# Attention score bias terms folded into the projected keys, with the set-up of the folded constants spread over ScalarE and VectorE

A Trainium2 kernel in raw Bass, reviewed for correctness before it was run.

## The reference

~~~python
import numpy as np
import jax
import jax.numpy as jnp
def _softmax(x, axis=-1):
    return jax.nn.softmax(x, axis=axis)
def _gelu(x):
    return jax.nn.gelu(x, approximate=True)
def _silu(x):
    return jax.nn.silu(x)
def _sigmoid(x):
    return jax.nn.sigmoid(x)
def _layernorm(x, axis=-1, eps=1e-05):
    m = jnp.mean(x, axis=axis, keepdims=True)
    v = jnp.var(x, axis=axis, keepdims=True)
    return (x - m) / jnp.sqrt(v + eps)
def _scatter_add(tgt, idx, src, axis=0):
    return tgt.at[idx].add(src)
def _segment_sum(src, seg, n):
    return jax.ops.segment_sum(src, seg, n)
kernel_name = 'mk_xattn_ffn_d1_seqx_r4_22b2cf'
def setup_inputs(seed: int=0):
    np.random.seed(seed)
    _w = jnp.asarray
    def _rec_inputs():
        import jax
        import jax.numpy as jnp
        _rk = jax.random.key(seed)
        x = 7.22e-05 + 1 * jax.random.normal(jax.random.fold_in(_rk, 1), (16, 256, 256), jnp.float32)
        _lenS = 256 - jax.random.randint(jax.random.fold_in(_rk, 7), (16,), 0, max(1, 256 // 4) + 1, jnp.int32)
        _lenS2 = 120 - jax.random.randint(jax.random.fold_in(_rk, 8), (16,), 0, max(1, 120 // 4) + 1, jnp.int32)
        _ctx_1024P = jax.random.normal(jax.random.fold_in(_rk, 11), (16, 16, 256), jnp.float32)
        _ctx_1024c = jax.random.dirichlet(jax.random.fold_in(_rk, 511), 0.3 * jnp.ones((16,), jnp.float32), (16, 120))
        _ctx_1024t = jnp.einsum('bsk,bkd->bsd', _ctx_1024c, _ctx_1024P)
        _ctx_1024t = _ctx_1024t * jax.lax.rsqrt(jnp.mean(jnp.square(_ctx_1024t)) + 1e-12) * 0.953939
        ctx_1024 = 4.13588e-05 + 0.999923 * (_ctx_1024t + 0.3 * jax.random.normal(jax.random.fold_in(_rk, 611), (16, 120, 256), jnp.float32))
        return (x, ctx_1024)
    x, ctx_1024 = _rec_inputs()
    def _L0_xattn_setup():
        import jax, jax.numpy as jnp
        import numpy as np
        import math
        B, SQ, SK, D = (4, 512, 512, 256)
        key = jax.random.key(seed)
        ks = jax.random.split(key, 9)
        s = 1.0 / math.sqrt(D)
        return {'q': jax.random.normal(ks[0], (B, SQ, D), jnp.float32), 'k': jax.random.normal(ks[1], (B, SK, D), jnp.float32), 'v': jax.random.normal(ks[2], (B, SK, D), jnp.float32), 'Wq': jax.random.normal(ks[3], (D, D), jnp.float32) * s, 'bq': jax.random.normal(ks[4], (D,), jnp.float32) * s, 'Wk': jax.random.normal(ks[5], (D, D), jnp.float32) * s, 'bk': jax.random.normal(ks[6], (D,), jnp.float32) * s, 'Wv': jax.random.normal(ks[7], (D, D), jnp.float32) * s, 'bv': jax.random.normal(ks[8], (D,), jnp.float32) * s}
    _L0_xattn_all = _L0_xattn_setup()
    _L0_xattn_in = {k: v for k, v in _L0_xattn_all.items() if k in ('Wq', 'bq', 'Wk', 'bk', 'Wv', 'bv')}
    del _L0_xattn_all
    def _L0_ffn_setup():
        import jax, jax.numpy as jnp
        import numpy as np
        E = 8
        TOP_K = 2
        H = 256
        F = 1024
        LN_EPS = 1e-12
        key = jax.random.key(seed)
        ks = jax.random.split(key, 9)
        s = lambda k, shape, scale: jax.random.normal(k, shape, dtype=jnp.float32) * scale
        return {'hidden_states': s(ks[0], (4, 512, H), 1.0), 'Wr': s(ks[1], (E, H), 0.02), 'br': jnp.zeros((E,), jnp.float32), 'W1': s(ks[2], (E, F, H), 0.02), 'b1': jnp.zeros((E, F), jnp.float32), 'W2': s(ks[3], (E, H, F), 0.02), 'b2': jnp.zeros((E, H), jnp.float32), 'ln_w': jnp.ones((H,), jnp.float32), 'ln_b': jnp.zeros((H,), jnp.float32)}
    _L0_ffn_all = _L0_ffn_setup()
    _L0_ffn_in = {k: v for k, v in _L0_ffn_all.items() if k in ('Wr', 'br', 'W1', 'b1', 'W2', 'b2', 'ln_w', 'ln_b')}
    del _L0_ffn_all
    return {'x': x, 'ctx_1024': ctx_1024, 'L0_xattn_Wq': _L0_xattn_in['Wq'], 'L0_xattn_bq': _L0_xattn_in['bq'], 'L0_xattn_Wk': _L0_xattn_in['Wk'], 'L0_xattn_bk': _L0_xattn_in['bk'], 'L0_xattn_Wv': _L0_xattn_in['Wv'], 'L0_xattn_bv': _L0_xattn_in['bv'], 'L0_ffn_Wr': _L0_ffn_in['Wr'], 'L0_ffn_br': _L0_ffn_in['br'], 'L0_ffn_W1': _L0_ffn_in['W1'], 'L0_ffn_b1': _L0_ffn_in['b1'], 'L0_ffn_W2': _L0_ffn_in['W2'], 'L0_ffn_b2': _L0_ffn_in['b2'], 'L0_ffn_ln_w': _L0_ffn_in['ln_w'], 'L0_ffn_ln_b': _L0_ffn_in['ln_b']}
def reference(x, ctx_1024, L0_xattn_Wq, L0_xattn_bq, L0_xattn_Wk, L0_xattn_bk, L0_xattn_Wv, L0_xattn_bv, L0_ffn_Wr, L0_ffn_br, L0_ffn_W1, L0_ffn_b1, L0_ffn_W2, L0_ffn_b2, L0_ffn_ln_w, L0_ffn_ln_b):
    import jax
    import jax.numpy as jnp
    def _L0_xattn_ref(q, k, v, Wq, bq, Wk, bk, Wv, bv):
        import jax, jax.numpy as jnp
        import numpy as np
        import math
        B, SQ, SK, D = (4, 512, 512, 256)
        qp = jnp.einsum('bsd,ed->bse', q, Wq) + bq
        kp = jnp.einsum('bsd,ed->bse', k, Wk) + bk
        vp = jnp.einsum('bsd,ed->bse', v, Wv) + bv
        scale = 1.0 / jnp.sqrt(jnp.asarray(kp.shape[-1], qp.dtype))
        scores = jnp.einsum('bqd,bkd->bqk', qp, kp) * scale
        attn = jax.nn.softmax(scores, axis=-1)
        return jnp.einsum('bqk,bkd->bqd', attn, vp)
    def _L0_ffn_ref(hidden_states, Wr, br, W1, b1, W2, b2, ln_w, ln_b):
        import jax, jax.numpy as jnp
        import numpy as np
        E = 8
        TOP_K = 2
        H = 256
        F = 1024
        LN_EPS = 1e-12
        bsz, seqlen, h = hidden_states.shape
        x = hidden_states.reshape(-1, h)
        logits = x @ Wr.T + br
        topk_vals, topk_idx = jax.lax.top_k(logits, TOP_K)
        topk_w = jax.nn.softmax(topk_vals, axis=-1)
        out = jnp.zeros_like(x)
        for e in range(E):
            cw = jnp.sum(topk_w * (topk_idx == e), axis=-1)
            y = jax.nn.gelu(x @ W1[e].T + b1[e], approximate=False) @ W2[e].T + b2[e]
            out = out + cw[:, None] * y
        z = out + x
        mu = jnp.mean(z, axis=-1, keepdims=True)
        var = jnp.mean(jnp.square(z - mu), axis=-1, keepdims=True)
        z = (z - mu) * jax.lax.rsqrt(var + LN_EPS) * ln_w + ln_b
        return z.reshape(bsz, seqlen, h)
    x = x + _L0_xattn_ref(_layernorm(x, axis=-1), ctx_1024, ctx_1024, L0_xattn_Wq, L0_xattn_bq, L0_xattn_Wk, L0_xattn_bk, L0_xattn_Wv, L0_xattn_bv)
    x = x + _L0_ffn_ref(_layernorm(x, axis=-1), L0_ffn_Wr, L0_ffn_br, L0_ffn_W1, L0_ffn_b1, L0_ffn_W2, L0_ffn_b2, L0_ffn_ln_w, L0_ffn_ln_b)
    return x
_drawn_inputs = setup_inputs
def setup_inputs(seed=0):
    import zlib
    import numpy as np
    out = dict(_drawn_inputs(seed))
    spreads = {'L0_ffn_br': (0.0, 0.1),
     'L0_ffn_b1': (0.0, 0.676),
     'L0_ffn_b2': (0.0, 0.1),
     'L0_ffn_ln_w': (1.0, 0.2),
     'L0_ffn_ln_b': (0.0, 0.1)}
    factors = {'L0_xattn_bq': 4.64, 'L0_xattn_bk': 8.0}
    for name, (base, spread) in spreads.items():
        noise = np.random.default_rng([zlib.crc32(name.encode()), seed]).standard_normal(out[name].shape)
        drawn = base * np.exp(spread * noise) if base else spread * noise
        out[name] = jnp.asarray(drawn.astype(out[name].dtype))
    for name, factor in factors.items():
        out[name] = (out[name] * factor).astype(out[name].dtype)
    return out
~~~

## The kernel before

This version passed the check below.

Parts that the change does not touch are left out, as marked.

~~~python
from contextlib import ExitStack
import concourse.bass as bass
from concourse import mybir
F32 = mybir.dt.float32
F16 = mybir.dt.float16
BF16 = mybir.dt.bfloat16
I32 = mybir.dt.int32
U32 = mybir.dt.uint32
ALU = mybir.AluOpType
ACT = mybir.ActivationFunctionType
AX = mybir.AxisListType
P = 128
EPS_LN = 1e-5
EPS_FFN = 1e-12
W_SCALE = 64.0
def at_least(eng, sem, n):
    if not (isinstance(n, int) and n <= 0):
        eng.wait_ge(sem, n)
def alone(eng, sem, n, tally):
    if not (isinstance(n, int) and n <= 0):
        eng.wait_ge(sem, n)
        eng.sem_inc(tally, 1)
def build(nc, x, ctx_in, Wq, bq, Wk, bk, Wv, bv, Wr, br, W1, b1, W2, b2, ln_w, ln_b, out):
    NB, SQ, D = x.shape
    SK = ctx_in.shape[1]
    E, FF, _ = W1.shape
    KD = D // P
    KF = FF // P
    TJ = SQ // P
    NT = NB * TJ
    TOK = NB * SQ
    TOPK = 2
    TB = 2
    BT = TB * P
    BLOCKS = TOPK * TOK // BT + E - 1
    PER_EXPERT = TOK // BT
    TABLE = E * PER_EXPERT + E
    UNITS = TABLE * TB
    SCALE = float(D) ** -0.5
    assert KD == 2 and TJ == 2 and NB == 2 * E and BLOCKS % 2 == 1 and SK <= P
    slot_table = nc.dram_tensor("slot_table", (UNITS * P, 2), I32).ap()
    tokens_dram = nc.dram_tensor("tokens_dram", (TOK, D), F32).ap()
    expert_rows = nc.dram_tensor("expert_rows", (TOPK * TOK + UNITS * P, D), F32).ap()
# ... lines 44 to 52 left out
    with ExitStack() as stack:
        def sb(name, shape, dt=F32):
            return stack.enter_context(nc.sbuf_tensor(name, shape, dt))
        def sem(name):
            return stack.enter_context(nc.semaphore(name))
        def sem2(name):
            return [sem(f"{name}{i}") for i in range(2)]
        WE = KF * D
# ... lines 61 to 64 left out
        x1 = sb("x1", [P, NB, TJ, D])
        ident = sb("ident", [P, P])
        ones = sb("ones", [P, P])
        before = sb("before", [P, P], BF16)
        ones_bf = sb("ones_bf", [P, P], BF16)
        iota8 = sb("iota8", [P, E])
        slot0 = sb("slot0", [P, E])
        minus_half = sb("minus_half", [P, 2, TJ])
        ids = sb("ids", [P, NT * TOPK, 2], I32)
        mt = sb("mt", [P, KD, D])
        wv_ext = sb("wv_ext", [P, KD, D + 1])
        wrt = sb("wrt", [P, KD, E])
        g_col = sb("g_col", [P, KD])
        ident_c = sb("ident_c", [P, P])
        bv_bc = sb("bv_bc", [P, D])
        br_bc = sb("br_bc", [P, E])
        b1t = sb("b1t", [P, E * KF])
        stage = [sb(f"stage{i}", [P, KF * D]) for i in range(2)]
        late_lo = w2lo[:, (E - 2) * WE:].bitcast(F32)
        late_hi = w2hi[:, (E - 2) * WE:].bitcast(F32)
        wqkv = late_lo[:, 0:3 * KD * D].rearrange("p (w k d) -> p w k d", w=3, k=KD)
        wr_in = late_hi[0:E, 0:D]
        b1_in = late_hi[0:E * KF, D:D + P]
        bqk = sb("bqk", [P, 2, KD])
        bq_rep = late_hi[:, 512:512 + KD * P].rearrange("p (k q) -> p k q", k=KD)
        c_col = sb("c_col", [P, 1])
        PADS = -(-UNITS // P)
        pad_rows = [late_hi[:, 1024 + 2 * P * i:1024 + 2 * P * (i + 1)].bitcast(I32).rearrange("p (q c) -> p q c", c=2)
# ... lines 93 to 101 left out
        xn2 = [sb(f"xn2_{i}", [P, TJ, D]) for i in range(2)]
        xnt = sb("xnt", [P, KD, SQ])
        work = sb("work", [P, KD * SQ + 2 * KD * SK + 2 * D + 2 * SK + TJ * SK + TJ * P])
        cut = [0]
        def piece(rows, cols):
            cut[0] += cols
            return work[0:rows, cut[0] - cols:cut[0]]
        xn2t = piece(P, KD * SQ).rearrange("p (k q) -> p k q", k=KD)
        ctxt = piece(P, KD * SK).rearrange("p (k s) -> p k s", k=KD)
        kt = piece(P, KD * SK).rearrange("p (k s) -> p k s", k=KD)
        v_sb = [piece(SK, D) for i in range(2)]
        s_diag = [piece(SK, SK) for i in range(2)]
        top = sb("top", [P, TJ])
        neg = sb("neg", [P, TJ])
        probs = piece(P, TJ * SK).rearrange("p (j s) -> p j s", j=TJ)
        psum_p = sb("psum_p", [P, TJ])
        rinv = sb("rinv", [P, TJ])
        pt = piece(SK, TJ * P).rearrange("p (j q) -> p j q", j=TJ)
        lg = sb("lg", [P, TJ, E])
        mx = sb("mx", [P, TJ, E])
        ix = sb("ix", [P, TJ, E], U32)
        ixf = sb("ixf", [P, TJ, TOPK])
# ... lines 124 to 156 left out
        xg, y_sb = xn, xn2
        xparts = xnt[:, :, :].rearrange("p k q -> p (k q)").bitcast(F16).rearrange("p (i k q) -> p i k q", i=2, k=KD)
        xhi, xlo = xparts[:, 0, :, :], xparts[:, 1, :, :]
        h32 = stage[0][:, :]
# ... lines 161 to 169 left out
        o_sb = [w1lo_f[:, 12 + 2 * i:14 + 2 * i, :] for i in range(2)]
        xf_sb = [w1lo_f[:, 26 + 2 * i:28 + 2 * i, :] for i in range(2)]
        st3 = [w1lo_f[:, 18 + i, 0:TJ * 6].rearrange("p (j s) -> p j s", j=TJ) for i in range(2)]
        mv3 = [w1lo_f[:, 21 + i, 0:TJ * 2].rearrange("p (j s) -> p j s", j=TJ) for i in range(2)]
        rn3 = [w1lo_f[:, 23 + i, 0:2 * TJ].rearrange("p (r j) -> p r j", r=2) for i in range(2)]
        bank = [stack.enter_context(nc.psum_tensor(f"bank{i}", [P, 512], F32)) for i in range(8)]
        b_x = bank[0][:, :].rearrange("p (k q) -> p k q", k=KD)
        b_ctxt = bank[1][:, 0:KD * SK].rearrange("p (k s) -> p k s", k=KD)
        b_kt = bank[1][:, 256:256 + KD * SK].rearrange("p (k s) -> p k s", k=KD)
        b_v = bank[2][0:SK, 0:D + 1]
        b_s = bank[3][:, 0:TJ * SK].rearrange("p (j s) -> p j s", j=TJ)
        b_pt = bank[3][0:SK, 256:512].rearrange("p (j q) -> p j q", j=TJ)
        b_o = bank[4][:, :].rearrange("p (j d) -> p j d", j=TJ)
        b_lg = bank[5][:, 0:TJ * E].rearrange("p (j e) -> p j e", j=TJ)
        b_rank = bank[5][:, 64:64 + TJ * E].rearrange("p (j e) -> p j e", j=TJ)
        b_w = [bank[6][:, :], bank[7][:, :]]
        f_h = bank[0:4]
        f_x = bank[4][:, :].rearrange("p (k q) -> p k q", k=KD)
        f_y = [bank[5 + t][:, 0:D] for t in range(TB)]
        b_out = [bank[i][:, :].rearrange("p (j d) -> p j d", j=TJ) for i in range(2)]
        HB = len(f_h)
        consts_pool = sem("consts_pool")
        pool_self = sem("pool_self")
        proj_w_loaded = sem("proj_w_loaded")
        small_loaded = sem("small_loaded")
        late_loaded = sem("late_loaded")
        shift_loaded = sem("shift_loaded")
        shift_split = sem("shift_split")
        table_blank = sem("table_blank")
        bq_spread = sem("bq_spread")
        setup_mm = sem("setup_mm")
        setup_ev = sem("setup_ev")
        x_loaded = sem2("x_loaded")
        ctx_loaded = sem2("ctx_loaded")
        w_loaded = sem2("w_loaded")
        dve_self = sem("dve_self")
        xn_ready = sem("xn_ready")
        stats_ready = sem("stats_ready")
        rn_ready = sem("rn_ready")
        rn2_kept = sem("rn2_kept")
# ... lines 210 to 215 left out
        v_mm = sem("v_mm")
        v_ready = sem("v_ready")
        xt_mm = sem("xt_mm")
        xnt_ready = sem("xnt_ready")
        s_mm = sem("s_mm")
        max_ready = sem("max_ready")
        exp_ready = sem("exp_ready")
        pt_mm = sem("pt_mm")
# ... lines 224 to 276 left out
        N_SMALL = 6
        PEEL = 8
        GROUPS = 3
        LATE = 4
        SLOTS = (1, 3)
        ROUTED = 64
# ... lines 283 to 314 left out
        def _(sp):
            def load_rows_in(m, p):
# ... lines 317 to 319 left out
                at_least(sp, ctxt_mm, b - 1)
                sp.dma_start(ctx_sb[p][0:SK, :], ctx_v[:, bass.ds(b, 1), :].rearrange("p a d -> p (a d)")).then_inc(ctx_loaded[p], 16)
            def load_weights(m, p):
                b = 2 * m + p
# ... lines 324 to 342 left out
            for w, src in enumerate((Wq, Wk, Wv)):
                sp.dma_start(wqkv[:, w, :, :], src.rearrange("(k p) d -> p k d", p=P)).then_inc(proj_w_loaded, 16)
            with nc.allow_non_contiguous_dma(reason="two short bias columns"):
                sp.dma_start(bqk[:, 0, :], bq.rearrange("(k p) -> p k", p=P)).then_inc(small_loaded, 16)
                sp.dma_start(bqk[:, 1, :], bk.rearrange("(k p) -> p k", p=P)).then_inc(small_loaded, 16)
            sp.dma_start(wr_in, Wr).then_inc(small_loaded, 16)
            sp.dma_start(b1_in, b1.rearrange("e (c p) -> (e c) p", p=P)).then_inc(small_loaded, 16)
            sp.dma_start(bv_bc[:, :], bv.partition_broadcast(P)).then_inc(small_loaded, 16)
            sp.dma_start(br_bc[:, :], br.partition_broadcast(P)).then_inc(small_loaded, 16)
            load_rows_in(0, 0)
# ... lines 353 to 358 left out
            load_weights(0, 1)
            def step(t, u, measure, project, attend, renorm, route, publish):
                ahead = measure is not None and not (isinstance(t, int) and t < 2)
                if ahead:
# ... lines 363 to 414 left out
        def _(pool):
# ... lines 416 to 436 left out
            def then_self(ins):
                tick[0] += 1
                ins.then_inc(pool_self, 1)
                pool.wait_ge(pool_self, tick[0])
            def norm(count, mean, var, nmu, ve, half, scale, shift, eps, ready):
                nc.gpsimd.tensor_scalar(nmu, mean, -1.0, None, ALU.mult)
                nc.gpsimd.tensor_scalar(ve, var, eps, None, ALU.add).then_inc(norm_self, 1)
                pool.wait_ge(norm_self, 2 * count + 1)
                nc.gpsimd.tensor_tensor(scale, ve, half, ALU.pow).then_inc(norm_self, 1)
                pool.wait_ge(norm_self, 2 * count + 2)
                nc.gpsimd.tensor_tensor(shift, nmu, scale, ALU.mult).then_inc(ready, 1)
            def step(t, u, measure, project, attend, renorm, route, publish):
                if measure is not None or renorm is not None:
                    w = slice(0 if measure is not None else 1, 2 if renorm is not None else 1)
# ... lines 451 to 499 left out
            pool.wait_ge(blocks_ready, 1)
            pool.wait_ge(setup_ev, 5)
            for p in range(2):
                pool.wait_ge(xn2_stored[p], 16 * NB // 2)
# ... lines 504 to 525 left out
            def affine(m, p):
# ... lines 527 to 529 left out
                nc.gpsimd.tensor_tensor(zw_sb[p], zn_sb[p], lnw_bc[:, :].unsqueeze(1).to_broadcast([P, TJ, D]),
                                        ALU.mult).then_inc(zw_ready, 1)
            finish(0, 0)
            finish(0, 1)
# ... lines 534 to 545 left out
        def _(pe):
            pe.wait_ge(consts_pool, 2)
            pe.wait_ge(proj_w_loaded, 48)
            wq, wk, wv = (wqkv[:, i, :, :] for i in range(3))
            for c in range(KD):
                for k in range(KD):
                    ins = nc.tensor.matmul(bank[c][:, 0:D], wk[:, k, c * P:(c + 1) * P], wq[:, k, :],
                                           start=(k == 0), stop=(k == KD - 1))
            ins.then_inc(setup_mm, 1)
            for k in range(KD):
                for c in range(KD):
                    ins = nc.tensor.transpose(bank[2 + c][:, k * P:(k + 1) * P], wv[:, k, c * P:(c + 1) * P], ident[:, :])
            ins.then_inc(setup_mm, 1)
            pe.wait_ge(small_loaded, 16 * N_SMALL)
            for c in range(KD):
                nc.tensor.transpose(bank[4][:, c * E:(c + 1) * E], wr_in[:, c * P:(c + 1) * P], ident[0:E, 0:E])
            nc.tensor.transpose(bank[4][:, 64:64 + E * KF], b1_in, ident[0:E * KF, 0:E * KF]).then_inc(setup_mm, 1)
            pe.wait_ge(bq_spread, 1)
            for c in range(KD):
                for k in range(KD):
# ... lines 566 to 571 left out
            for k in range(KD):
                ins = nc.tensor.matmul(bank[5][:, 4:5], bq_rep[:, k, :], bqk[:, 1, k:k + 1],
                                       start=(k == 0), stop=(k == KD - 1))
            ins.then_inc(setup_mm, 2)
            pe.wait_ge(setup_ev, 5)
            def transpose_group(t, project, i):
                if group_of(t, project, i) is None:
# ... lines 579 to 583 left out
                for q in range(4):
# ... lines 585 to 588 left out
                    else:
                        col = (e % 4) * 4 * P + (k * 2 * P + c * P if second_w else c * D + k * P)
                    ins = nc.tensor.transpose(b_w[w][:, q * P:(q + 1) * P], stage[p][:, col:col + P], ident[:, :])
                ins.then_inc(w_mm, 1)
            def turned(out, src, count):
                for k in range(KD):
                    for j in range(TJ):
                        ins = nc.tensor.transpose(out[:, k, j * P:(j + 1) * P], src[:, j, k * P:(k + 1) * P], ident[:, :])
                ins.then_inc(count, 1)
            def step(t, u, measure, project, attend, renorm, route, publish):
                if attend is not None:
                    ma, pa = attend
                    a = 2 * ma + pa
                    pe.wait_ge(xnt_ready, a + 1)
                    pe.wait_ge(kt_ready, a + 1)
                    pe.wait_ge(v_ready, a + 1)
                    at_least(pe, pt_ready, a)
                    for j in range(TJ):
                        for k in range(KD):
                            nc.tensor.matmul(b_s[:, j, :], xnt[:, k, j * P:(j + 1) * P], kt[:, k, :],
                                             start=(k == 0), stop=False)
                        ins = nc.tensor.matmul(b_s[:, j, :], ones[0:SK, :], s_diag[pa], start=False, stop=True)
                    ins.then_inc(s_mm, 1)
                if project is not None:
                    m, p = project
                    b = 2 * m + p
                    pe.wait_ge(ctx_loaded[p], 16 * (m + 1))
                    at_least(pe, kt_ready, b)
                    for k in range(KD):
                        ins = nc.tensor.transpose(b_ctxt[:, k, :], ctx_sb[p][0:SK, k * P:(k + 1) * P], ident[0:SK, 0:SK])
                    ins.then_inc(ctxt_mm, 1)
                transpose_group(t, project, 0)
                if route is not None:
                    mr, pr = route
                    r = 2 * mr + pr
                    pe.wait_ge(xn2_ready, r + 1)
                    pe.wait_ge(xnt_ready, min(t - 1, NB) if isinstance(t, int) else t - 1)
                    turned(b_x, xn2[pr], x2t_mm)
                if project is not None:
                    pe.wait_ge(ctxt_ready, b + 1)
                    at_least(pe, v_ready, b)
                    for cols in (slice(0, D), slice(D, D + 1)):
                        for k in range(KD):
                            ins = nc.tensor.matmul(b_v[:, cols], ctxt[:, k, :], wv_ext[:, k, cols],
                                                   start=(k == 0), stop=(k == KD - 1))
                    ins.then_inc(v_mm, 1)
                if publish is not None:
                    mk, pk = publish
                    pe.wait_ge(chosen_ready, 2 * mk + pk + 1)
                    at_least(pe, seen_ready, 2 * mk + pk)
                    nc.tensor.matmul(b_rank[:, 0, :], before[:, :], chosen[:, 0, :], start=True, stop=False)
                    nc.tensor.matmul(b_rank[:, 0, :], ones_bf[:, :], seen[:, :], start=False, stop=True)
                    nc.tensor.matmul(b_rank[:, 1, :], before[:, :], chosen[:, 1, :], start=True, stop=False)
                    nc.tensor.matmul(b_rank[:, 1, :], ones_bf[:, :], chosen[:, 0, :], start=False, stop=False)
                    nc.tensor.matmul(b_rank[:, 1, :], ones_bf[:, :], seen[:, :], start=False, stop=True).then_inc(rank_mm, 1)
                if project is not None:
                    pe.wait_ge(xn_ready, b + 1)
                    at_least(pe, xn2t_ready, b - 2)
                    turned(b_x, xn[p], xt_mm)
                if project is not None:
                    for c in range(KD):
                        for k in range(KD):
                            ins = nc.tensor.matmul(b_kt[:, c, :], mt[:, k, c * P:(c + 1) * P], ctxt[:, k, :],
                                                   start=(k == 0), stop=(k == KD - 1))
                    ins.then_inc(k_mm, 1)
                if attend is not None:
                    pe.wait_ge(exp_ready, a + 1)
                    for j in range(TJ):
                        ins = nc.tensor.transpose(b_pt[:, j, :], probs[:, j, :], ident[:, :])
                    ins.then_inc(pt_mm, 1)
                transpose_group(t, project, 1)
# ... lines 660 to 677 left out
            pe.wait_ge(slots_ready, NB)
            nc.tensor.matmul(bank[5][:, 0:E], ones_bf[:, :], seen[:, :], start=True, stop=True).then_inc(count_mm, 1)
            late_groups(transpose_group, 0, 8)
            pe.wait_ge(blocks_ready, 1)
# ... lines 682 to 734 left out
            LAST = BLOCKS // 2 - 1
# ... lines 736 to 749 left out
            def sum_up(m, p):
                b = 2 * m + p
                at_least(pe, o_ready, b - 1)
                for j in range(TJ):
                    nc.tensor.matmul(b_out[p][:, j, :], ident[:, :], x1[:, bass.ds(b, 1), j, :].rearrange("p a d -> p (a d)"),
                                     start=True, stop=False)
                    ins = nc.tensor.matmul(b_out[p][:, j, :], ones_bf[0:3, :], lnb_parts, start=False, stop=True)
                ins.then_inc(out_mm, 1)
            sum_up(0, 0)
            sum_up(0, 1)
            with pe.Fori(1, NB // 2) as m:
                sum_up(m, 0)
                sum_up(m, 1)
        @block.scalar
        def _(act):
            act.wait_ge(setup_mm, 2)
            for c in range(KD):
                nc.scalar.copy(mt[:, c, :], bank[c][:, 0:D])
                ins = nc.scalar.copy(wv_ext[:, c, 0:D], bank[2 + c][:, 0:D])
            ins.then_inc(setup_ev, 1)
            act.wait_ge(setup_mm, 3)
            nc.scalar.copy(wrt[:, :, :], bank[4][:, 0:KD * E].rearrange("p (k e) -> p k e", k=KD))
            nc.scalar.copy(b1t[:, :], bank[4][:, 64:64 + E * KF]).then_inc(setup_ev, 1)
            act.wait_ge(setup_mm, 5)
            nc.scalar.copy(wv_ext[:, :, D], bank[5][:, 0:2])
            nc.scalar.copy(g_col[:, :], bank[5][:, 2:4])
            nc.scalar.copy(c_col[:, :], bank[5][:, 4:5]).then_inc(setup_ev, 1)
            act.wait_ge(setup_ev, 3)
            nc.scalar.activation(ident_c[:, :], ident[:, :], ACT.Identity, scale=c_col[:, 0:1]).then_inc(setup_ev, 2)
            act.wait_ge(setup_ev, 5)
            act.wait_ge(table_blank, 16 * PADS)
            def high_part(t, project, i):
                if group_of(t, project, i) is None:
                    return
                n, w, p, second_w, e, g, starts = group_of(t, project, i)
                act.wait_ge(w_mm, n + 1)
                dst = w2hi if second_w else w1hi
                nc.scalar.activation(dst[:, bass.ds(e * WE + g * 512, 512)], b_w[w], ACT.Copy,
                                     scale=W_SCALE).then_inc(whi_ready, 1)
            def normalised(out, batch, u, which, done):
                for j in range(TJ):
                    ins = nc.scalar.activation(out[:, j, :], x1[:, bass.ds(batch, 1), j, :].rearrange("p a d -> p (a d)"),
                                               ACT.Identity, bias=rn[u][:, which, 1, j:j + 1], scale=rn[u][:, which, 0, j:j + 1])
                ins.then_inc(done, 1)
            def step(t, u, measure, project, attend, renorm, route, publish):
                if project is not None:
                    m, p = project
                    b = 2 * m + p
                    act.wait_ge(ctxt_mm, b + 1)
                    nc.scalar.copy(ctxt[:, :, :], b_ctxt).then_inc(ctxt_ready, 1)
                if route is not None:
                    mr, pr = route
                    r = 2 * mr + pr
                    act.wait_ge(x2t_mm, r + 1)
                    at_least(act, lg_mm, r)
                    nc.scalar.copy(xn2t[:, :, :], b_x).then_inc(xn2t_ready, 1)
                if attend is not None:
                    ma, pa = attend
                    a = 2 * ma + pa
                    act.wait_ge(max_ready, a + 1)
                    for j in range(TJ):
                        ins = nc.scalar.activation(probs[:, j, :], b_s[:, j, :], ACT.Exp, bias=neg[:, j:j + 1],
                                                   scale=SCALE, accum_out=psum_p[:, j:j + 1])
                    ins.then_inc(exp_ready, 1)
                high_part(t, project, 0)
                if project is not None:
                    act.wait_ge(xt_mm, b + 1)
                    nc.scalar.copy(xnt[:, :, :], b_x).then_inc(xnt_ready, 1)
                if project is not None:
                    act.wait_ge(k_mm, b + 1)
                    for c in range(KD):
                        ins = nc.scalar.activation(kt[:, c, :], b_kt[:, c, :], ACT.Identity, bias=g_col[:, c:c + 1])
                    ins.then_inc(kt_ready, 1)
                if attend is not None:
                    act.wait_ge(pt_mm, a + 1)
                    nc.scalar.copy(pt[:, :, :], b_pt).then_inc(pt_ready, 1)
                high_part(t, project, 1)
                if measure is not None:
# ... lines 828 to 843 left out
            nc.scalar.activation(gexp, gexp, ACT.Exp).then_inc(gate_exp, 1)
            nc.scalar.activation(c_col[:, :], c_col[:, :], ACT.Gelu)
            late_groups(high_part, 2, 8)
            def x_high(m, p):
                j = 2 * m + p
                act.wait_ge(xg_mm, j + 1)
                at_least(act, h_mm, HB * j)
                nc.scalar.copy(xhi, f_x).then_inc(xhi_ready, 1)
            def gelu(m, p, q):
                j = 2 * m + p
# ... lines 854 to 885 left out
            def normal(m, p):
# ... lines 887 to 889 left out
                for j in range(TJ):
                    ins = nc.scalar.activation(zn_sb[p][:, j, :], z_sb[p][:, j, :], ACT.Identity,
                                               bias=rn3[p][:, 1, j:j + 1], scale=rn3[p][:, 0, j:j + 1])
                ins.then_inc(zn_ready, 1)
            def store(m, p):
# ... lines 895 to 915 left out
                store(m, p)
        @block.vector
        def _(dve):
            tick = [0]
            def chain(ins):
                tick[0] += 1
                ins.then_inc(dve_self, 1)
                dve.wait_ge(dve_self, tick[0])
            dve.wait_ge(small_loaded, 16 * N_SMALL)
            nc.vector.tensor_copy(bq_rep, bqk[:, 0, :].unsqueeze(2).to_broadcast([P, KD, P])).then_inc(bq_spread, 1)
            def low_part(t, project, i):
                if group_of(t, project, i) is None:
                    return
                n, w, p, second_w, e, g, starts = group_of(t, project, i)
                dve.wait_ge(whi_ready, n + 1)
                hi, lo = (w2hi, w2lo) if second_w else (w1hi, w1lo)
                col = bass.ds(e * WE + g * 512, 512)
                nc.vector.scalar_tensor_tensor(out=lo[:, col], in0=b_w[w], scalar=W_SCALE, in1=hi[:, col],
                                               op0=ALU.mult, op1=ALU.subtract).then_inc(wlo_ready, 1)
            def rows_of(batch, j):
                return x1[:, bass.ds(batch, 1), j, :].rearrange("p a d -> p (a d)")
            def step(t, u, measure, project, attend, renorm, route, publish):
                m, p = project or (0, 0)
                ma, pa = attend or (0, 0)
                mr, pr = route or (0, 0)
                mk, pk = publish or (0, 0)
                b, a, r, k = 2 * m + p, 2 * ma + pa, 2 * mr + pr, 2 * mk + pk
                if attend is not None:
                    dve.wait_ge(s_mm, a + 1)
                    nc.vector.tensor_reduce(top[:, :], b_s, AX.X, ALU.max).then_inc(max_self, 1)
                if attend is not None:
                    dve.wait_ge(max_self, 2 * a + 1)
                    nc.vector.tensor_scalar(neg[:, :], top[:, :], -SCALE, None, ALU.mult).then_inc(max_ready, 1)
                measured = [(w, 2 * z[0] + z[1]) for w, z in enumerate((measure, renorm)) if z is not None]
                if measured:
                    at_least(dve, rn_ready, t - 1)
                    if measure is not None:
                        alone(dve, x_loaded[measure[1]], 16 * (measure[0] + 1), tally_dve)
                    if renorm is not None:
                        alone(dve, x1_ready, t - 2, tally_dve)
                    for w, n in measured:
                        for j in range(TJ):
                            ins = nc.vector.bn_stats(st[u][:, w, j, :], rows_of(n, j))
                    ins.then_inc(stats_self, 1)
                if publish is not None:
                    dve.wait_ge(rank_mm, k + 1)
                    nc.vector.tensor_tensor(slot_e[:, :, :], b_rank, slot0[:, :].unsqueeze(1).to_broadcast([P, TJ, E]), ALU.add).then_inc(slot_self, 1)
                    dve.wait_ge(chosen_ready, k + 1)
                    nc.vector.tensor_tensor(seen[:, :], seen[:, :], chosen[:, 0, :], ALU.add).then_inc(slot_self, 1)
                if publish is not None:
                    dve.wait_ge(slot_self, 5 * k + 2)
                    nc.vector.tensor_tensor(seen[:, :], seen[:, :], chosen[:, 1, :], ALU.add).then_inc(seen_ready, 1)
                    for j in range(TJ):
                        ins = nc.vector.tensor_tensor(prod[:, j, :, :], oh[:, j, :, :],
                                                      slot_e[:, j, :].unsqueeze(1).to_broadcast([P, TOPK, E]), ALU.mult)
                        ins.then_inc(slot_self, 1)
                if measured:
# ... lines 973 to 977 left out
                if publish is not None:
                    dve.wait_ge(slot_self, 5 * k + 4)
                    nc.vector.tensor_reduce(slotf[:, :], prod[:, :, :, :].rearrange("p j k e -> p (j k) e"), AX.X, ALU.add).then_inc(slot_self, 1)
                low_part(t, project, 0)
                if publish is not None:
                    at_least(dve, published[pk], ROUTED * mk)
                    dve.wait_ge(slot_self, 5 * k + 5)
                    nc.vector.tensor_copy(slots[pk][:, :], slotf[:, :]).then_inc(slots_ready, 1)
                if project is not None:
                    dve.wait_ge(v_mm, b + 1)
                    if isinstance(b, int) and b == 0:
                        dve.wait_ge(setup_ev, 5)
                    nc.vector.tensor_tensor(v_sb[p], b_v[:, 0:D], bv_bc[0:SK, :], ALU.add)
                    nc.vector.scalar_tensor_tensor(out=s_diag[p], in0=ident[0:SK, 0:SK], scalar=b_v[:, D:D + 1],
                                                   in1=ident_c[0:SK, 0:SK], op0=ALU.mult, op1=ALU.add).then_inc(v_ready, 1)
                if attend is not None:
                    dve.wait_ge(exp_ready, a + 1)
                    nc.vector.reciprocal(rinv[:, :], psum_p[:, :]).then_inc(max_self, 1)
                if route is not None:
                    dve.wait_ge(lg_mm, r + 1)
                    nc.vector.tensor_tensor(lg[:, :, :], b_lg, br_bc[:, :].unsqueeze(1).to_broadcast([P, TJ, E]), ALU.add).then_inc(top_self, 1)
                low_part(t, project, 1)
                if route is not None:
                    alone(dve, top_self, 5 * r + 1, tally_dve)
                    for j in range(TJ):
                        ins = nc.vector.max(mx[:, j, :], lg[:, j, :])
                    ins.then_inc(top_self, 1)
                if attend is not None:
                    dve.wait_ge(o_mm, a + 1)
                    dve.wait_ge(max_self, 2 * a + 2)
                    for j in range(TJ):
                        ins = nc.vector.scalar_tensor_tensor(out=rows_of(a, j), in0=b_o[:, j, :], scalar=rinv[:, j:j + 1],
                                                             in1=rows_of(a, j), op0=ALU.mult, op1=ALU.add)
                    ins.then_inc(x1_ready, 1)
                if route is not None:
                    alone(dve, top_self, 5 * r + 2, tally_dve)
                    for j in range(TJ):
                        ins = nc.vector.max_index(ix[:, j, :], mx[:, j, :], lg[:, j, :])
                    ins.then_inc(top_self, 1)
# ... lines 1017 to 1020 left out
                if route is not None:
                    dve.wait_ge(top_self, 5 * r + 4)
                    nc.vector.tensor_tensor(oh[:, :, :, :].rearrange("p j k e -> p (j k) e"),
                                            iota8[:, :].unsqueeze(1).to_broadcast([P, TJ * TOPK, E]),
                                            ixf[:, :, :].rearrange("p j k -> p (j k)").unsqueeze(2).to_broadcast([P, TJ * TOPK, E]),
                                            ALU.is_equal).then_inc(top_self, 1)
                if route is not None:
                    dve.wait_ge(top_self, 5 * r + 5)
                    nc.vector.tensor_tensor(chosen[:, :, :], oh[:, :, 0, :], oh[:, :, 1, :], ALU.add).then_inc(chosen_ready, 1)
                low_part(t, project, 3)
            steps(dve, step, 5)
            dve.wait_ge(count_mm, 1)
            chain(nc.vector.tensor_scalar(cnt, bank[5][:, 0:E], float(BT - 1), None, ALU.add))
            chain(nc.vector.tensor_scalar(nblk_i, cnt, BT.bit_length() - 1, None, ALU.arith_shift_right))
            chain(nc.vector.tensor_copy(nblk, nblk_i))
            chain(nc.vector.tensor_copy(endb[0], nblk))
            for s, d in enumerate((1, 2, 4)):
                nc.vector.tensor_copy(endb[s + 1][:, 0:d], endb[s][:, 0:d])
                chain(nc.vector.tensor_tensor(endb[s + 1][:, d:E], endb[s][:, d:E], endb[s][:, 0:E - d], ALU.add))
            ends = endb[3].unsqueeze(1).to_broadcast([P, BLOCKS, E])
            chain(nc.vector.tensor_tensor(passed, ends, jota[:, :].unsqueeze(2).to_broadcast([P, BLOCKS, E]), ALU.is_le))
            nc.vector.tensor_reduce(eidf, passed[:, :, 0:E - 1], AX.X, ALU.add)
# ... lines 1043 to 1052 left out
            g2 = gate[:, :, :, :].rearrange("p b j k -> p (b j) k")
            nc.vector.tensor_tensor(gexp, v2[:, :, 1], v2[:, :, 0], ALU.subtract).then_inc(gate_diff, 1)
            dve.wait_ge(gate_exp, 1)
            chain(nc.vector.tensor_scalar(gsum, gexp, 1.0, None, ALU.add))
# ... lines 1057 to 1059 left out
            def x_low(m, p):
                j = 2 * m + p
                dve.wait_ge(xhi_ready, j + 1)
                nc.vector.tensor_tensor(xlo, f_x, xhi, ALU.subtract).then_inc(xlo_ready, 1)
            def split(m, p, parts=range(HB)):
                j = 2 * m + p
                for q in parts:
# ... lines 1067 to 1070 left out
                    dve.wait_ge(hhi_ready, HB * j + q + 1)
                    nc.vector.tensor_tensor(hlo[:, s], h32[:, s], hhi[:, s], ALU.subtract).then_inc(split_ready, 1)
            def y_out(m, p):
                j = 2 * m + p
# ... lines 1075 to 1096 left out
            nc.vector.scalar_tensor_tensor(out=lnb_parts, in0=lnb_split[2], scalar=ident[0:3, 2:3], in1=lnb_rest[3],
                                           op0=ALU.mult, op1=ALU.add).then_inc(shift_split, 1)
            x_low(0, 1)
            split(0, 0)
# ... lines 1101 to 1139 left out
            def finish(m, p):
# ... lines 1141 to 1143 left out
                at_least(dve, stored[p], 16 * m)
                nc.vector.tensor_tensor(o_sb[p], b_out[p], zw_sb[p], ALU.add).then_inc(o_ready, 1)
            for m in range(2):
                for p in range(2):
# ... lines 1148 to 1158 left out
_INS = ['x', 'ctx_1024', 'L0_xattn_Wq', 'L0_xattn_bq', 'L0_xattn_Wk', 'L0_xattn_bk', 'L0_xattn_Wv', 'L0_xattn_bv',
        'L0_ffn_Wr', 'L0_ffn_br', 'L0_ffn_W1', 'L0_ffn_b1', 'L0_ffn_W2', 'L0_ffn_b2', 'L0_ffn_ln_w', 'L0_ffn_ln_b']
_OUTS = [((16, 256, 256), 'float32')]
def kernel(**inputs):
# ... lines 1163 to 1168 left out
    for name in _INS:
        a = _np.ascontiguousarray(inputs[name])
        arrays[f"in_{name}_dram"] = a
        args.append(nc.dram_tensor(f"in_{name}_dram", a.shape, _mybir.dt.from_np(a.dtype), kind="ExternalInput").ap())
    for i, (shape, dtype) in enumerate(_OUTS):
        dt = _mybir.dt.from_np(_np.dtype(dtype))
        args.append(nc.dram_tensor(f"out_{i}_dram", shape, dt, kind="ExternalOutput").ap())
# ... lines 1176 to 1180 left out
~~~

## The change

The per-key bias term and the constant of the attention scores used to reach PSUM through an extra matmul per query tile against a diagonal matrix. The new version uses the fact that a layer-normed row sums to zero. It stores `xnt` as xn + 1 and adds a per-key lift to `kt`, so the ordinary two matmuls yield the whole score. The lift and the softmax scale are folded once into `mt` and `g_col` at set-up, which removes `s_diag`, `ident_c` and the extra column of `wv_ext`. The row maximum also comes out already negated from a single reduction.

~~~diff
--- before.py
+++ after.py
@@ -71,12 +71,14 @@
         slot0 = sb("slot0", [P, E])
         minus_half = sb("minus_half", [P, 2, TJ])
         ids = sb("ids", [P, NT * TOPK, 2], I32)
         mt = sb("mt", [P, KD, D])
-        wv_ext = sb("wv_ext", [P, KD, D + 1])
+        wvt = sb("wvt", [P, KD, D])
+        row_sum = sb("row_sum", [P, KD])
+        lift = sb("lift", [P, KD])
+        bq_net = sb("bq_net", [P, KD])
         wrt = sb("wrt", [P, KD, E])
         g_col = sb("g_col", [P, KD])
-        ident_c = sb("ident_c", [P, P])
         bv_bc = sb("bv_bc", [P, D])
         br_bc = sb("br_bc", [P, E])
         b1t = sb("b1t", [P, E * KF])
         stage = [sb(f"stage{i}", [P, KF * D]) for i in range(2)]
@@ -109,10 +111,8 @@
         xn2t = piece(P, KD * SQ).rearrange("p (k q) -> p k q", k=KD)
         ctxt = piece(P, KD * SK).rearrange("p (k s) -> p k s", k=KD)
         kt = piece(P, KD * SK).rearrange("p (k s) -> p k s", k=KD)
         v_sb = [piece(SK, D) for i in range(2)]
-        s_diag = [piece(SK, SK) for i in range(2)]
-        top = sb("top", [P, TJ])
         neg = sb("neg", [P, TJ])
         probs = piece(P, TJ * SK).rearrange("p (j s) -> p j s", j=TJ)
         psum_p = sb("psum_p", [P, TJ])
         rinv = sb("rinv", [P, TJ])
@@ -175,9 +175,9 @@
         bank = [stack.enter_context(nc.psum_tensor(f"bank{i}", [P, 512], F32)) for i in range(8)]
         b_x = bank[0][:, :].rearrange("p (k q) -> p k q", k=KD)
         b_ctxt = bank[1][:, 0:KD * SK].rearrange("p (k s) -> p k s", k=KD)
         b_kt = bank[1][:, 256:256 + KD * SK].rearrange("p (k s) -> p k s", k=KD)
-        b_v = bank[2][0:SK, 0:D + 1]
+        b_v = bank[2][0:SK, 0:D]
         b_s = bank[3][:, 0:TJ * SK].rearrange("p (j s) -> p j s", j=TJ)
         b_pt = bank[3][0:SK, 256:512].rearrange("p (j q) -> p j q", j=TJ)
         b_o = bank[4][:, :].rearrange("p (j d) -> p j d", j=TJ)
         b_lg = bank[5][:, 0:TJ * E].rearrange("p (j e) -> p j e", j=TJ)
@@ -196,8 +196,9 @@
         shift_loaded = sem("shift_loaded")
         shift_split = sem("shift_split")
         table_blank = sem("table_blank")
         bq_spread = sem("bq_spread")
+        lift_ready = sem("lift_ready")
         setup_mm = sem("setup_mm")
         setup_ev = sem("setup_ev")
         x_loaded = sem2("x_loaded")
         ctx_loaded = sem2("ctx_loaded")
@@ -604,11 +605,10 @@
                     pe.wait_ge(v_ready, a + 1)
                     at_least(pe, pt_ready, a)
                     for j in range(TJ):
                         for k in range(KD):
-                            nc.tensor.matmul(b_s[:, j, :], xnt[:, k, j * P:(j + 1) * P], kt[:, k, :],
-                                             start=(k == 0), stop=False)
-                        ins = nc.tensor.matmul(b_s[:, j, :], ones[0:SK, :], s_diag[pa], start=False, stop=True)
+                            ins = nc.tensor.matmul(b_s[:, j, :], xnt[:, k, j * P:(j + 1) * P], kt[:, k, :],
+                                                   start=(k == 0), stop=(k == KD - 1))
                     ins.then_inc(s_mm, 1)
                 if project is not None:
                     m, p = project
                     b = 2 * m + p
@@ -626,12 +626,10 @@
                     turned(b_x, xn2[pr], x2t_mm)
                 if project is not None:
                     pe.wait_ge(ctxt_ready, b + 1)
                     at_least(pe, v_ready, b)
-                    for cols in (slice(0, D), slice(D, D + 1)):
-                        for k in range(KD):
-                            ins = nc.tensor.matmul(b_v[:, cols], ctxt[:, k, :], wv_ext[:, k, cols],
-                                                   start=(k == 0), stop=(k == KD - 1))
+                    for k in range(KD):
+                        ins = nc.tensor.matmul(b_v, ctxt[:, k, :], wvt[:, k, :], start=(k == 0), stop=(k == KD - 1))
                     ins.then_inc(v_mm, 1)
                 if publish is not None:
                     mk, pk = publish
                     pe.wait_ge(chosen_ready, 2 * mk + pk + 1)
@@ -763,20 +761,21 @@
         @block.scalar
         def _(act):
             act.wait_ge(setup_mm, 2)
             for c in range(KD):
-                nc.scalar.copy(mt[:, c, :], bank[c][:, 0:D])
-                ins = nc.scalar.copy(wv_ext[:, c, 0:D], bank[2 + c][:, 0:D])
+                nc.scalar.activation(mt[:, c, :], bank[c][:, 0:D], ACT.Copy, accum_out=row_sum[:, c:c + 1])
+                ins = nc.scalar.copy(wvt[:, c, :], bank[2 + c][:, 0:D])
             ins.then_inc(setup_ev, 1)
             act.wait_ge(setup_mm, 3)
             nc.scalar.copy(wrt[:, :, :], bank[4][:, 0:KD * E].rearrange("p (k e) -> p k e", k=KD))
             nc.scalar.copy(b1t[:, :], bank[4][:, 64:64 + E * KF]).then_inc(setup_ev, 1)
             act.wait_ge(setup_mm, 5)
-            nc.scalar.copy(wv_ext[:, :, D], bank[5][:, 0:2])
-            nc.scalar.copy(g_col[:, :], bank[5][:, 2:4])
-            nc.scalar.copy(c_col[:, :], bank[5][:, 4:5]).then_inc(setup_ev, 1)
+            nc.scalar.mul(c_col[:, :], bank[5][:, 4:5], SCALE / D).then_inc(setup_ev, 1)
             act.wait_ge(setup_ev, 3)
-            nc.scalar.activation(ident_c[:, :], ident[:, :], ACT.Identity, scale=c_col[:, 0:1]).then_inc(setup_ev, 2)
+            act.wait_ge(lift_ready, 1)
+            for c in range(KD):
+                nc.scalar.activation(mt[:, c, :], mt[:, c, :], ACT.Identity, bias=lift[:, c:c + 1], scale=SCALE)
+            nc.scalar.activation(g_col[:, :], bank[5][:, 2:4], ACT.Identity, bias=c_col[:, 0:1], scale=SCALE).then_inc(setup_ev, 2)
             act.wait_ge(setup_ev, 5)
             act.wait_ge(table_blank, 16 * PADS)
             def high_part(t, project, i):
                 if group_of(t, project, i) is None:
@@ -808,14 +807,14 @@
                     a = 2 * ma + pa
                     act.wait_ge(max_ready, a + 1)
                     for j in range(TJ):
                         ins = nc.scalar.activation(probs[:, j, :], b_s[:, j, :], ACT.Exp, bias=neg[:, j:j + 1],
-                                                   scale=SCALE, accum_out=psum_p[:, j:j + 1])
+                                                   accum_out=psum_p[:, j:j + 1])
                     ins.then_inc(exp_ready, 1)
                 high_part(t, project, 0)
                 if project is not None:
                     act.wait_ge(xt_mm, b + 1)
-                    nc.scalar.copy(xnt[:, :, :], b_x).then_inc(xnt_ready, 1)
+                    nc.scalar.activation(xnt[:, :, :], b_x, ACT.Copy, bias=1.0).then_inc(xnt_ready, 1)
                 if project is not None:
                     act.wait_ge(k_mm, b + 1)
                     for c in range(KD):
                         ins = nc.scalar.activation(kt[:, c, :], b_kt[:, c, :], ACT.Identity, bias=g_col[:, c:c + 1])
@@ -921,9 +920,16 @@
                 tick[0] += 1
                 ins.then_inc(dve_self, 1)
                 dve.wait_ge(dve_self, tick[0])
             dve.wait_ge(small_loaded, 16 * N_SMALL)
-            nc.vector.tensor_copy(bq_rep, bqk[:, 0, :].unsqueeze(2).to_broadcast([P, KD, P])).then_inc(bq_spread, 1)
+            dve.wait_ge(proj_w_loaded, 48)
+            chain(nc.vector.tensor_reduce(bq_net[:, :], wqkv[:, 0, :, :], AX.X, ALU.add))
+            chain(nc.vector.tensor_tensor(bq_net[:, :], bqk[:, 0, :], bq_net[:, :], ALU.subtract))
+            nc.vector.tensor_copy(bq_rep, bq_net[:, :].unsqueeze(2).to_broadcast([P, KD, P])).then_inc(bq_spread, 1)
+            dve.wait_ge(setup_mm, 5)
+            dve.wait_ge(setup_ev, 1)
+            chain(nc.vector.tensor_tensor(lift[:, :], bank[5][:, 0:KD], row_sum[:, :], ALU.subtract))
+            nc.vector.tensor_scalar(lift[:, :], lift[:, :], SCALE / D, None, ALU.mult).then_inc(lift_ready, 1)
             def low_part(t, project, i):
                 if group_of(t, project, i) is None:
                     return
                 n, w, p, second_w, e, g, starts = group_of(t, project, i)
@@ -941,12 +947,9 @@
                 mk, pk = publish or (0, 0)
                 b, a, r, k = 2 * m + p, 2 * ma + pa, 2 * mr + pr, 2 * mk + pk
                 if attend is not None:
                     dve.wait_ge(s_mm, a + 1)
-                    nc.vector.tensor_reduce(top[:, :], b_s, AX.X, ALU.max).then_inc(max_self, 1)
-                if attend is not None:
-                    dve.wait_ge(max_self, 2 * a + 1)
-                    nc.vector.tensor_scalar(neg[:, :], top[:, :], -SCALE, None, ALU.mult).then_inc(max_ready, 1)
+                    nc.vector.tensor_reduce(neg[:, :], b_s, AX.X, ALU.max, negate=True).then_inc(max_ready, 1)
                 measured = [(w, 2 * z[0] + z[1]) for w, z in enumerate((measure, renorm)) if z is not None]
                 if measured:
                     at_least(dve, rn_ready, t - 1)
                     if measure is not None:
@@ -986,11 +989,9 @@
                 if project is not None:
                     dve.wait_ge(v_mm, b + 1)
                     if isinstance(b, int) and b == 0:
                         dve.wait_ge(setup_ev, 5)
-                    nc.vector.tensor_tensor(v_sb[p], b_v[:, 0:D], bv_bc[0:SK, :], ALU.add)
-                    nc.vector.scalar_tensor_tensor(out=s_diag[p], in0=ident[0:SK, 0:SK], scalar=b_v[:, D:D + 1],
-                                                   in1=ident_c[0:SK, 0:SK], op0=ALU.mult, op1=ALU.add).then_inc(v_ready, 1)
+                    nc.vector.tensor_tensor(v_sb[p], b_v, bv_bc[0:SK, :], ALU.add).then_inc(v_ready, 1)
                 if attend is not None:
                     dve.wait_ge(exp_ready, a + 1)
                     nc.vector.reciprocal(rinv[:, :], psum_p[:, :]).then_inc(max_self, 1)
                 if route is not None:
@@ -1003,9 +1004,9 @@
                         ins = nc.vector.max(mx[:, j, :], lg[:, j, :])
                     ins.then_inc(top_self, 1)
                 if attend is not None:
                     dve.wait_ge(o_mm, a + 1)
-                    dve.wait_ge(max_self, 2 * a + 2)
+                    dve.wait_ge(max_self, a + 1)
                     for j in range(TJ):
                         ins = nc.vector.scalar_tensor_tensor(out=rows_of(a, j), in0=b_o[:, j, :], scalar=rinv[:, j:j + 1],
                                                              in1=rows_of(a, j), op0=ALU.mult, op1=ALU.add)
                     ins.then_inc(x1_ready, 1)
~~~

## The check

The check is the build for the chip, then a run in the instruction-level simulator with its race detector on. The run must end, and the outputs must be finite and agree with the reference within bounds. The ways it can end:

A. it passes
B. a data race: two accesses to the same memory (SBUF, PSUM or DRAM) that nothing orders, a PSUM bank conflict among them
C. a semaphore race: a wait that different increments can meet, or an increment or clear that is not ordered with a wait and can change what the wait sees
D. deadlock or hang: instructions wait on each other for ever, whether the build finds the cycle, the simulator stops, or the run times out
E. NaN or inf turns up in an output or on the way
F. wrong values: finite, but they differ from the reference by more than the check allows
G. a read of memory that was never written or still holds another tile's data, or an access out of bounds
H. the build refuses the kernel: no space, an operand or instruction that the hardware rules do not allow, or a check of the builder such as low-precision accumulation
I. the chip stops the program with an error

## The review, before the run

**Algebra.** The product Σ_d (xn_d + 1)·K_ds equals xn·K plus Σ_d K_ds. With `mt` scaled by SCALE and raised by `lift` = SCALE/D·(Wkᵀbq − row_sum), and `g_col` = SCALE·Wqᵀbk + SCALE/D·bk·(bq − Σ_d Wq), the column sum becomes SCALE·(kp·bq), bk included. `bq_net` reduces `wqkv[:, 0, :, :]` over d, which is the right axis. This assumes the unshown matmuls still fill columns 0:2 from `bqk[:, 0]`. The lift is about 0.005, so a residual row sum of 1e-5 is harmless, and rounding xn + 1 costs about 1e-7. Safe.

**Score path.** The accumulation groups now run `start=(k == 0), stop=(k == KD - 1)`, and both j groups run in turn in bank 3. `neg` for a+1 is written after `s_mm` a+2. PE sends that only after `pt_ready` a+1, which follows the exp that read the old `neg`. Safe.

**Counts.** `max_self` now rises once per attend (the reciprocal), and its wait is `a + 1`. `max_ready` still rises once, on the reduction. `v_ready` rises once, on the `v_sb` write. `setup_ev` goes 1, 2, 3, then +2 to 5. `lift_ready` rises once. `chain` brings `dve_self` to 3, and `tick` carries on from there.

**Deadlock.** DVE sends `bq_spread` before it waits on `setup_mm` 5. PE needs `bq_spread` for that 5, and ACT needs `lift_ready` only afterwards. There is no cycle.

**Set-up SBUF.** `row_sum` and `mt` are complete at `setup_ev` 1. ACT rewrites `mt` in place after `setup_ev` 3 and `lift_ready`, and `c_col` is covered by the same 3. PE starts its steps only after `setup_ev` 5. DVE's read of Wq in the late weight area ends well before that area is reused. Safe.

**Space and forms.** `work` keeps its size while `piece` uses 240 fewer columns. Total SBUF shrinks slightly. `ACT.Copy` with an immediate bias and `tensor_reduce(..., negate=True)` look legal, with a small risk of refusal.

**Least trust: bank 5 during set-up.** Previously ACT alone read this bank after `setup_mm` 5. Now two engines read it:

- ACT: `act.wait_ge(setup_mm, 5)`, then `nc.scalar.mul(c_col[:, :], bank[5][:, 4:5], SCALE / D).then_inc(setup_ev, 1)`.
- DVE: `dve.wait_ge(setup_mm, 5)`, `dve.wait_ge(setup_ev, 1)`, then `nc.vector.tensor_tensor(lift[:, :], bank[5][:, 0:KD], row_sum[:, :], ALU.subtract)`.

Both are released by the same PE increment. `setup_ev` 1 comes from the earlier `mt`/`wvt` copies, so it says nothing about the `c_col` read, which raises the count to 3. ACT waits for `lift_ready` only after its `mul`. Nothing orders the two reads in either direction, and in time they start almost together.

The columns are disjoint (0:2 and 4:5), but both operands cover all 128 partitions of one 2 KiB bank. The Trainium skill's page "PSUM — Partial Sum Buffer" states that two engines on one bank and quadrant at once collide, reads against reads included. Disjoint columns do not help, and colliding reads can return wrong data.

The later `g_col` read of `bank[5][:, 2:4]` is safe because it comes after `lift_ready`. A DVE wait on `setup_ev` 3 would close the gap: ACT sends that 3 without needing DVE's lift, so no cycle arises.

The visible parts of the earlier version have no unordered pair of ACT and DVE reads on one bank, so its pass does not show that the detector tolerates one. The open question is whether the detector counts two reads as a bank conflict.

Chances: A 0.41, B 0.48, C 0.02, D 0.01, E 0.01, F 0.03, G 0.01, H 0.03, I 0.00.

Forecast: B

## The result

The version failed with a data race.

~~~text
PsumBankConflict: PSUM bank conflict (core 0): DVE READ(bank5) and the earlier Activation READ(bank5) both use PSUM bank 5, partitions 0-31, and nothing orders them: the earlier instruction is Activation instruction #7 and engine DVE is only synchronized with Activation instructions through #4. Two engines may not access one 2048-byte PSUM bank within the same 32-partition quadrant at the same time, reads included and whether or not their bytes overlap (here partitions 0-127 on Activation and 0-127 on DVE): the bank is one single-ported RAM per partition and the hardware does not arbitrate. On trn2 the NEFF runs to completion and NRT reports TRAINIUM_NC_ERROR_TYPE_PSUM_COLLISION (NRT_EXEC_COMPLETED_WITH_ERR, code 1004), a colliding read can return corrupted data and a colliding Activation or DVE write is mostly dropped; measured for every pairing of a PE write, an Activation read or write and a DVE read or write in one block, clean across quadrants and across banks. Order the two with a semaphore wait, or put them on different banks. (neuron-cc's scheduler fences such pairs, in a pass concourse does not run; Tile serializes the accesses to each PSUM bank.)
Prior Instruction I-4561 : ACT Activation wait:S[setup_mm]>=5 out=[dt.float32@c_col_set:[[1, 128], [1, 1]]] in=[dt.float32@bank5_set+4:[[512, 128], [1, 1]], 0, 0.000244140625, 0] func=ActivationFunctionType.Identity  update:S[setup_ev]++1
Current Instruction I-5426 : DVE TensorTensor wait:S[setup_ev]>=1 out=[dt.float32@lift_set:[[2, 128], [1, 2]]] in=[dt.float32@bank5_set:[[512, 128], [1, 2]], dt.float32@row_sum_set:[[2, 128], [1, 2]]] op=AluOpType.subtract  update:S[dve_self]++1
~~~

## The repair

A later version passed the same check. Against the failing version:

~~~diff
--- before.py
+++ after.py
@@ -69,18 +69,19 @@
         ones_bf = sb("ones_bf", [P, P], BF16)
         iota8 = sb("iota8", [P, E])
         slot0 = sb("slot0", [P, E])
         minus_half = sb("minus_half", [P, 2, TJ])
         ids = sb("ids", [P, NT * TOPK, 2], I32)
         mt = sb("mt", [P, KD, D])
         wvt = sb("wvt", [P, KD, D])
         row_sum = sb("row_sum", [P, KD])
         lift = sb("lift", [P, KD])
+        w_bias = sb("w_bias", [P, KD])
         bq_net = sb("bq_net", [P, KD])
         wrt = sb("wrt", [P, KD, E])
         g_col = sb("g_col", [P, KD])
         bv_bc = sb("bv_bc", [P, D])
         br_bc = sb("br_bc", [P, E])
         b1t = sb("b1t", [P, E * KF])
         stage = [sb(f"stage{i}", [P, KF * D]) for i in range(2)]
         late_lo = w2lo[:, (E - 2) * WE:].bitcast(F32)
         late_hi = w2hi[:, (E - 2) * WE:].bitcast(F32)
@@ -763,18 +764,19 @@
             act.wait_ge(setup_mm, 2)
             for c in range(KD):
                 nc.scalar.activation(mt[:, c, :], bank[c][:, 0:D], ACT.Copy, accum_out=row_sum[:, c:c + 1])
                 ins = nc.scalar.copy(wvt[:, c, :], bank[2 + c][:, 0:D])
             ins.then_inc(setup_ev, 1)
             act.wait_ge(setup_mm, 3)
             nc.scalar.copy(wrt[:, :, :], bank[4][:, 0:KD * E].rearrange("p (k e) -> p k e", k=KD))
             nc.scalar.copy(b1t[:, :], bank[4][:, 64:64 + E * KF]).then_inc(setup_ev, 1)
             act.wait_ge(setup_mm, 5)
+            nc.scalar.copy(w_bias[:, :], bank[5][:, 0:KD])
             nc.scalar.mul(c_col[:, :], bank[5][:, 4:5], SCALE / D).then_inc(setup_ev, 1)
             act.wait_ge(setup_ev, 3)
             act.wait_ge(lift_ready, 1)
             for c in range(KD):
                 nc.scalar.activation(mt[:, c, :], mt[:, c, :], ACT.Identity, bias=lift[:, c:c + 1], scale=SCALE)
             nc.scalar.activation(g_col[:, :], bank[5][:, 2:4], ACT.Identity, bias=c_col[:, 0:1], scale=SCALE).then_inc(setup_ev, 2)
             act.wait_ge(setup_ev, 5)
             act.wait_ge(table_blank, 16 * PADS)
             def high_part(t, project, i):
@@ -919,21 +921,20 @@
             def chain(ins):
                 tick[0] += 1
                 ins.then_inc(dve_self, 1)
                 dve.wait_ge(dve_self, tick[0])
             dve.wait_ge(small_loaded, 16 * N_SMALL)
             dve.wait_ge(proj_w_loaded, 48)
             chain(nc.vector.tensor_reduce(bq_net[:, :], wqkv[:, 0, :, :], AX.X, ALU.add))
             chain(nc.vector.tensor_tensor(bq_net[:, :], bqk[:, 0, :], bq_net[:, :], ALU.subtract))
             nc.vector.tensor_copy(bq_rep, bq_net[:, :].unsqueeze(2).to_broadcast([P, KD, P])).then_inc(bq_spread, 1)
-            dve.wait_ge(setup_mm, 5)
-            dve.wait_ge(setup_ev, 1)
-            chain(nc.vector.tensor_tensor(lift[:, :], bank[5][:, 0:KD], row_sum[:, :], ALU.subtract))
+            dve.wait_ge(setup_ev, 3)
+            chain(nc.vector.tensor_tensor(lift[:, :], w_bias[:, :], row_sum[:, :], ALU.subtract))
             nc.vector.tensor_scalar(lift[:, :], lift[:, :], SCALE / D, None, ALU.mult).then_inc(lift_ready, 1)
             def low_part(t, project, i):
                 if group_of(t, project, i) is None:
                     return
                 n, w, p, second_w, e, g, starts = group_of(t, project, i)
                 dve.wait_ge(whi_ready, n + 1)
                 hi, lo = (w2hi, w2lo) if second_w else (w1hi, w1lo)
                 col = bass.ds(e * WE + g * 512, 512)
                 nc.vector.scalar_tensor_tensor(out=lo[:, col], in0=b_w[w], scalar=W_SCALE, in1=hi[:, col],
~~~

## Which parts matter

Each of these was run through the same check:

- only the part of the repair at lines 78 to 78 (from `bq_net = sb("bq_net", [P, KD])`) of the failing version: failed with a data race, as before
- the repair without its part at lines 772 to 772 (from `nc.scalar.mul(c_col[:, :], bank[5][:, 4:5], SCALE / D).then_inc(setup_`) of the failing version: read memory that it had not written, or went out of bounds ("RuntimeError: Attempt to read data for sbuf tensor w_bias (id: 23) accessed memory that's uninitialized")
- the repair without its part at lines 928 to 930 (from `dve.wait_ge(setup_mm, 5)`) of the failing version: failed with a data race, as before

## Why

The fault is an unordered pair of reads of PSUM bank 5 during set-up, one by ScalarE and one by VectorE. Before the change, the visible set-up code read that bank from ScalarE alone. The change moved part of the work to VectorE and so added a second reader.

On ScalarE the read is `nc.scalar.mul(c_col[:, :], bank[5][:, 4:5], SCALE / D).then_inc(setup_ev, 1)`, after `act.wait_ge(setup_mm, 5)`. On VectorE it is `chain(nc.vector.tensor_tensor(lift[:, :], bank[5][:, 0:KD], row_sum[:, :], ALU.subtract))`, after `dve.wait_ge(setup_mm, 5)` and `dve.wait_ge(setup_ev, 1)`.

The numbers in the message can be counted from the code. ScalarE issues an activation and a copy for each of two values of `c`, which are #1 to #4, and #4 raises `setup_ev` to 1. The copies into `wrt` and `b1t` are #5 and #6, and #6 raises it to 2. The `mul` is #7 and raises it to 3.

A wait for 1 therefore covers ScalarE only through #4, while the conflicting read is #7. That is the tool's "engine DVE is only synchronized with Activation instructions through #4". The wait on `setup_mm` orders both readers after TensorE, but not against each other.

In the other direction, ScalarE waits for `lift_ready` only after the `mul`. The columns, 4:5 and 0:2, are disjoint, but both operands span partitions 0-127 of one bank, and the check works by bank and quadrant.

The repair has three parts:

- ScalarE gains `nc.scalar.copy(w_bias[:, :], bank[5][:, 0:KD])` before the `mul`.
- VectorE replaces its two waits with `dve.wait_ge(setup_ev, 3)` and reads `w_bias` in place of the bank.
- `w_bias` is declared in SBUF.

The VectorE lines are the cure. Without them the race returns as before. The copy supplies their data: without it the run stops on "sbuf tensor w_bias (id: 23) accessed memory that's uninitialized". The declaration alone changes nothing.

This is a real cure. After it VectorE makes no read of bank 5 in this set-up step, so ScalarE is its only reader there. The wait for 3 also keeps the data order. It follows the `mul`, which ScalarE issues after the copy and after `setup_mm` 5, so dropping VectorE's own `setup_mm` wait loses nothing.

A smaller repair is to keep the VectorE read of the bank and only raise its wait from `setup_ev` 1 to 3 (not run). The later `g_col` read already waits for `lift_ready`, which VectorE sends after its own read has completed, and ScalarE reaches 3 without needing the lift, so no cycle forms.

The failing run stopped here and says nothing about later code. The repaired version passed, so the folded algebra, the `negate=True` reduction and the new counts satisfy this check.

## On a chip

The Trainium skill's page "PSUM — Partial Sum Buffer" says the hardware does not arbitrate such a pair, reads against reads included: the run can end with status 1004 and a read can return wrong data, here in `lift` or `c_col`. That page's measurements of a ScalarE read against a VectorE read used streams of 16 accesses, and nothing shown measures whether these two very short reads would overlap in a given run, although the same `setup_mm` increment can release both.

## The review in hindsight

The review was right. The deciding step was to ask what `setup_ev` 1 actually covers. It found that the value "comes from the earlier `mt`/`wvt` copies, so it says nothing about the `c_col` read, which raises the count to 3". It then checked the other direction through `lift_ready`, and set aside the disjoint columns because the rule goes by bank and quadrant.

One flaw is the weight of 0.41 left on a pass. The doubt was whether the detector counts two reads as a conflict, yet the check names a PSUM bank conflict under B, and the skill page the review cited counts two reads as a collision on the chip. Another is the closing of the Wq read with "ends well before that area is reused", which argues from time. The order can be named: `wqkv` lies in `w2lo`, whose visible writer is VectorE's own `low_part`, and `chain` makes VectorE wait for the reduction that reads Wq before it goes on.

The fix it suggested, a wait for `setup_ev` 3 alone, was not run. The repair that was run used that wait and also moved the read to SBUF.

## What to carry to other kernels

When work moves from one engine to another, list every PSUM bank the new engine touches and find a wait that orders it against each other engine on that bank in the same 32-partition quadrant, reads against reads and disjoint columns included. A shared wait on the producer orders each reader after the producer, not the readers against each other. For a counting semaphore, count which instruction raises it to the awaited value: here 1 covered ScalarE through its fourth instruction, and the conflict was with the seventh.
